# A change to a kernel

A Trainium2 kernel in raw Bass. Each change is traced through the code before it is run; then its result is given, and at the end why.

## The inputs

From the reference program:

~~~python
kernel_name = 'mk_dlrm_tower_d1_rec_r8_39d510'
~~~

The reference program's inputs, by name, type and shape:

~~~text
r_dense_features: float32 [512, 128]
ids: int32 [512, 26]
tbl_0: float32 [1250, 128]
tbl_1: float32 [1000, 128]
tbl_2: float32 [1000, 128]
tbl_3: float32 [125000, 128]
tbl_4: float32 [1250, 128]
tbl_5: float32 [12500, 128]
tbl_6: float32 [1250, 128]
tbl_7: float32 [12500, 128]
tbl_8: float32 [1250, 128]
tbl_9: float32 [1250, 128]
tbl_10: float32 [1250, 128]
tbl_11: float32 [1250, 128]
tbl_12: float32 [1000, 128]
tbl_13: float32 [1000, 128]
tbl_14: float32 [1000, 128]
tbl_15: float32 [12500, 128]
tbl_16: float32 [1250, 128]
tbl_17: float32 [1250, 128]
tbl_18: float32 [1000, 128]
tbl_19: float32 [1000, 128]
tbl_20: float32 [1250, 128]
tbl_21: float32 [12500, 128]
tbl_22: float32 [12500, 128]
tbl_23: float32 [12500, 128]
tbl_24: float32 [1000, 128]
tbl_25: float32 [1000, 128]
W_top1: float32 [607, 512]
b_top1: float32 [512]
W_top2: float32 [512, 256]
b_top2: float32 [256]
W_top3: float32 [256, 1]
~~~

## The kernel

This version passes the check below.

~~~python
from contextlib import ExitStack
import concourse.bass as bass
from concourse import mybir
F32 = mybir.dt.float32
F32R = mybir.dt.float32r
I32 = mybir.dt.int32
U32 = mybir.dt.uint32
ALU = mybir.AluOpType
ACT = mybir.ActivationFunctionType
def bass_dlrm_tower(nc, ids, dense, tables, small_ids, small_tables, w1_pairs, w1_dense, w2, params, out):
    P = 128
    B, D = dense.shape
    NT = len(tables)
    NL = len(small_tables)
    F = NT + NL + 1
    TILES = B // P
    SLOT = 32
    NS = P // SLOT
    NQ = P // NS
    HALF = (F - 1) // 2
    KP = w1_pairs.shape[0]
    NKP = w1_pairs.shape[1]
    H1 = w1_pairs.shape[2]
    H2 = w2.shape[2]
    J1, J2 = H1 // P, H2 // P
    GF = 4
    groups = [list(range(a, min(a + GF, NT))) for a in range(0, NT, GF)]
    NG = len(groups)
    QC = 8
    NCH = NQ // QC
    QB = 4
    KR = 125
    LK = [tbl.shape[0] // KR for tbl in small_tables]
    LKMAX = max(LK)
    RAW, OH = 3, 8
    assert all(k * KR == tbl.shape[0] for k, tbl in zip(LK, small_tables))
    def onehots_before(i):
        return sum(LK[:i])
    with ExitStack() as ctx:
        def sb(name, shape, dt=F32):
            return ctx.enter_context(nc.sbuf_tensor(name, shape, dt))
        def psum(name, shape):
            return ctx.enter_context(nc.psum_tensor(name, shape, F32))
        def sem(name):
            return ctx.enter_context(nc.semaphore(name))
        ids_sb = sb("ids_sb", [P, TILES, NT], I32)
        x_sb = sb("x_sb", [P, TILES, D])
        rows = sb("rows", [P, 2, NT, D])
        small_ids_sb = sb("small_ids_sb", [P, RAW, B], I32)
        table_sb = sb("table_sb", [P, RAW, LKMAX, D])
        table_hi = sb("table_hi", [P, 2, LKMAX, D], F32R)
        table_lo = sb("table_lo", [P, 2, LKMAX, D], F32R)
        onehot = sb("onehot", [P, OH, B], F32R)
        row_no_i = sb("row_no_i", [P, len(set(LK)), LKMAX], I32)
        row_no = sb("row_no", [P, len(set(LK)), LKMAX])
        ident = sb("ident", [P, P])
        featT = sb("featT", [P, TILES, NQ, NS, SLOT])
        xT = sb("xT", [P, TILES, P])
        gram = sb("gram", [P, 2, NQ, F])
        gramT = sb("gramT", [P, 2, F + HALF, SLOT])
        pairs = sb("pairs", [P, 2, F, HALF])
        pairsT = sb("pairsT", [P, 2, NKP, P])
        w1p_sb = sb("w1p_sb", [P, NKP, H1])
        w1d_sb = sb("w1d_sb", [P, 2, H1])
        w1x = sb("w1x", [P, H1])
        w2_sb = sb("w2_sb", [P, J1, H2])
        par_sb = sb("par_sb", [P, J1 + J2 + J2])
        h1T = sb("h1T", [P, 2, J1, P])
        h2T = sb("h2T", [P, 2, J2, P])
        y_sb = sb("y_sb", [1, P, TILES])
        tr_ps = psum("tr_ps", [P, 2, GF, P])
        gram_ps = psum("gram_ps", [P, 2, 2, 512])
        mlp_ps = psum("mlp_ps", [P, 2, 512])
        ids_in, x_in, w1p_in, w1d_in, w2_in, par_in = map(sem, (
            "ids_in", "x_in", "w1p_in", "w1d_in", "w2_in", "par_in"))
        rows_in = [[sem(f"rows_in_{t}_{g}") for g in range(NG)] for t in range(TILES)]
        ident_zero, ident_ready, pad_zero = sem("ident_zero"), sem("ident_ready"), sem("pad_zero")
        w1x_ready = sem("w1x_ready")
        table_in = [sem(f"table_in_{i}") for i in range(NL)]
        small_ids_in = [sem(f"small_ids_in_{i}") for i in range(NL)]
        iota_done, row_no_ready = sem("iota_done"), sem("row_no_ready")
        hi_ready, lo_ready, onehot_made = sem("hi_ready"), sem("lo_ready"), sem("onehot_made")
        onehot_used, lookup_stored = sem("onehot_used"), sem("lookup_stored")
        tr_done = sem("tr_done")
        dense_slot, tr_stored = sem("dense_slot"), sem("tr_stored")
        gram_done = sem("gram_done")
        diag_act, diag_dve = sem("diag_act"), sem("diag_dve")
        gramT_ready, pairs_ready = sem("gramT_ready"), sem("pairs_ready")
        pairsT_done, pairsT_ready = sem("pairsT_done"), sem("pairsT_ready")
        h1_done, h1_ready = sem("h1_done"), sem("h1_ready")
        h2_done, h2_ready = sem("h2_done"), sem("h2_ready")
        y_done, y_ready, y_out = sem("y_done"), sem("y_ready"), sem("y_out")
        LAST = TILES - 1
        def h1_block(t, j):
            if t == LAST:
                return (tr_ps[:, 0, 0, :], tr_ps[:, 1, 0, :], gram_ps[:, 0, 0, 0:P], gram_ps[:, 0, 1, 0:P])[j]
            return mlp_ps[:, j % 2, (j // 2) * P:(j // 2 + 1) * P]
        def turn(t, g):
            return 1 + t * NG + g
        block = ctx.enter_context(nc.Block())
        @block.sync
        def _(sp):
            def small_table(i):
                if i >= RAW:
                    sp.wait_ge(onehot_made, onehots_before(i - RAW + 1))
                src = small_tables[i].rearrange("(p k) d -> p k d", p=KR)
                for part in (slice(0, KR // 16 * 16), slice(KR // 16 * 16, KR)):
                    sp.dma_start(table_sb[part, i % RAW, 0:LK[i], :], src[part]).then_inc(table_in[i], 16)
                every = bass.AP(small_ids.tensor, small_ids[i:i + 1, :].offset, [[0, P], [1, B]])
                sp.dma_start(small_ids_sb[:, i % RAW, :], every).then_inc(small_ids_in[i], 16)
            sp.dma_start(ids_sb[:, :, :], ids.rearrange("(p t) f -> p t f", t=TILES)).then_inc(ids_in, 16)
            small_table(0)
            sp.dma_start(x_sb[:, :, :], dense.rearrange("(p t) d -> p t d", t=TILES)).then_inc(x_in, 16)
            for i in range(1, NL):
                small_table(i)
            sp.dma_start(par_sb[:, :], params).then_inc(par_in, 16)
            sp.dma_start(w1d_sb[:, :, :], w1_dense).then_inc(w1d_in, 16)
            sp.dma_start(w1p_sb[0:KP, :, :], w1_pairs).then_inc(w1p_in, 16)
            sp.dma_start(w2_sb[:, :, :], w2).then_inc(w2_in, 16)
            sp.wait_ge(y_ready, TILES)
            sp.dma_start(out.rearrange("(a p t) o -> a p (t o)", a=1, t=TILES), y_sb[:, :, :]).then_inc(y_out, 16)
            sp.wait_ge(y_out, 16)
        @block.gpsimd
        def _(pool):
            nc.gpsimd.memset(ident[:, :], 0.0).then_inc(ident_zero, 1)
            pool.wait_ge(ident_zero, 1)
            nc.gpsimd.affine_select(out=ident[:, :], in_=ident[:, :], compare_op=ALU.not_equal, fill=1.0,
                                    base=0, pattern=[[-1, P]], channel_multiplier=1).then_inc(ident_ready, 1)
            for m, n in enumerate(sorted(set(LK))):
                last = nc.gpsimd.iota(row_no_i[:, m, :], pattern=[[1, LKMAX]], base=0, channel_multiplier=n)
            last.then_inc(iota_done, 1)
            pool.wait_ge(ids_in, 16)
            for t in range(TILES):
                for g, fs in enumerate(groups):
                    if t >= 2:
                        pool.wait_ge(tr_done, turn(t - 2, g) + 1)
                    for f in fs:
                        pool.indirect_dma_start(
                            out=rows[:, t % 2, f, :], out_offset=None, in_=tables[f][:, :],
                            in_offset=bass.IndirectOffsetOnAxis(ap=ids_sb[:, t, f:f + 1].bitcast(U32), axis=0),
                        ).then_inc(rows_in[t][g], 16)
        def store_features(copy, t, g, n):
            fs = groups[g]
            src = tr_ps[:, n % 2, 0:len(fs), :].rearrange("d f (s q) -> d f s q", s=NS)
            dst = featT[:, t, :, :, 1 + fs[0]:2 + fs[-1]].rearrange("d q s f -> d f s q")
            return copy(dst, src)
        def store_diagonal(copy, t, c, s):
            src = gram_ps[SLOT * s:SLOT * (s + 1), (t * NCH + c) % 2, :, 0:QB * NS * F]
            src = src.rearrange("p b (q r g) -> p b q r g", q=QB, r=NS)[:, :, :, s, :]
            dst = gram[SLOT * s:SLOT * (s + 1), t % 2, c * QC:(c + 1) * QC, :]
            return copy(dst.rearrange("p (b q) g -> p b q g", q=QB), src)
        @block.scalar
        def _(act):
            def features(t, g):
                n = turn(t, g)
                act.wait_ge(tr_done, n + 1)
                store_features(nc.scalar.copy, t, g, n).then_inc(tr_stored, 1)
            def diagonals(t, c):
                act.wait_ge(gram_done, t * NCH + c + 1)
                if c == 0 and t >= 2:
                    act.wait_ge(gramT_ready, t - 1)
                for s in (0, 1):
                    last = store_diagonal(nc.scalar.copy, t, c, s)
                last.then_inc(diag_act, 1)
            def hidden1(t):
                if t >= 2:
                    act.wait_ge(h2_done, J2 * (t - 1))
                for j in range(J1):
                    act.wait_ge(h1_done, t * J1 + j + 1)
                    nc.scalar.activation(h1T[:, t % 2, j, :], h1_block(t, j), ACT.Relu,
                                         bias=par_sb[:, j:j + 1]).then_inc(h1_ready, 1)
            def hidden2(t):
                if t >= 2:
                    act.wait_ge(y_done, t - 1)
                for j in range(J2):
                    act.wait_ge(h2_done, t * J2 + j + 1)
                    nc.scalar.activation(h2T[:, t % 2, j, :], mlp_ps[:, j, 0:P], ACT.Relu,
                                         bias=par_sb[:, J1 + j:J1 + j + 1]).then_inc(h2_ready, 1)
            def result(t):
                act.wait_ge(y_done, t + 1)
                nc.scalar.copy(y_sb[0:1, :, t], mlp_ps[0:1, 0, 0:P]).then_inc(y_ready, 1)
            def high_part(i):
                act.wait_ge(table_in[i], 32)
                if i >= 2:
                    act.wait_ge(onehot_used, onehots_before(i - 1))
                nc.scalar.copy(table_hi[0:KR, i % 2, 0:LK[i], :],
                               table_sb[0:KR, i % RAW, 0:LK[i], :]).then_inc(hi_ready, 1)
            def store_lookup(i):
                act.wait_ge(onehot_used, onehots_before(i + 1))
                dst = featT[:, :, :, :, 1 + NT + i].rearrange("d t q s -> d t s q")
                src = gram_ps[:, i % 2, 0, :].rearrange("d (t s q) -> d t s q", t=TILES, s=NS)
                nc.scalar.copy(dst, src).then_inc(lookup_stored, 1)
            high_part(0)
            act.wait_ge(tr_done, 1)
            act.wait_ge(dense_slot, 1)
            nc.scalar.copy(xT[:, :, :], tr_ps[:, 0, :, :]).then_inc(tr_stored, 1)
            for i in range(NL):
                if i + 1 < NL:
                    high_part(i + 1)
                store_lookup(i)
                features(i // NG, i % NG)
            for g in range(NG):
                if turn(0, g) > NL:
                    features(0, g)
            act.wait_ge(par_in, 16)
            for t in range(TILES):
                for c in range(NCH):
                    diagonals(t, c)
                    if t >= 1:
                        if c == 1:
                            hidden1(t - 1)
                        if c == 2:
                            hidden2(t - 1)
                        if c == 3:
                            result(t - 1)
                if t + 1 < TILES:
                    for g in range(NG):
                        if turn(t + 1, g) > NL:
                            features(t + 1, g)
            hidden1(LAST)
            hidden2(LAST)
            result(LAST)
        @block.vector
        def _(dve):
            def diagonals(t, c):
                dve.wait_ge(gram_done, t * NCH + c + 1)
                for s in (2, 3):
                    last = store_diagonal(nc.vector.tensor_copy, t, c, s)
                last.then_inc(diag_dve, 1)
            def arrange_pairs(t):
                dve.wait_ge(diag_dve, NCH * (t + 1))
                dve.wait_ge(diag_act, NCH * (t + 1))
                src = gram[:, t % 2, :, :].rearrange("p q g -> p g q")
                nc.vector.transpose(gramT[:, t % 2, 0:F, :], src)
                nc.vector.transpose(gramT[:, t % 2, F:F + HALF, :], src[:, 0:HALF, :]).then_inc(gramT_ready, 1)
                dve.wait_ge(gramT_ready, t + 1)
                if t >= 2:
                    dve.wait_ge(pairsT_done, t - 1)
                flat = gramT[:, t % 2, :, :].rearrange("p g f -> p (g f)")
                diag = bass.AP(flat.tensor, flat.offset + SLOT, [list(flat.ap[0]), [SLOT + 1, F], [SLOT, HALF]])
                nc.vector.tensor_copy(pairs[:, t % 2, :, :], diag).then_inc(pairs_ready, 1)
            def pairs_turned(t):
                dve.wait_ge(pairsT_done, t + 1)
                if t >= 2:
                    dve.wait_ge(h1_done, J1 * (t - 1))
                nc.vector.tensor_copy(pairsT[0:KP, t % 2, :, :],
                                      mlp_ps[0:KP, 1, 0:NKP * P].rearrange("p (c b) -> p c b", c=NKP)
                                      ).then_inc(pairsT_ready, 1)
            def low_part(i):
                dve.wait_ge(hi_ready, i + 1)
                if i >= 2:
                    dve.wait_ge(onehot_used, onehots_before(i - 1))
                nc.vector.tensor_tensor(table_lo[0:KR, i % 2, 0:LK[i], :], table_sb[0:KR, i % RAW, 0:LK[i], :],
                                        table_hi[0:KR, i % 2, 0:LK[i], :].bitcast(F32),
                                        ALU.subtract).then_inc(lo_ready, 1)
            def onehots(i):
                dve.wait_ge(small_ids_in[i], 16)
                kind = sorted(set(LK)).index(LK[i])
                for k in range(LK[i]):
                    n = onehots_before(i) + k
                    if n >= OH:
                        dve.wait_ge(onehot_used, n - OH + 1)
                    nc.vector.tensor_scalar(onehot[0:KR, n % OH, :], small_ids_sb[0:KR, i % RAW, :],
                                            row_no[0:KR, kind, k:k + 1], None,
                                            ALU.is_equal).then_inc(onehot_made, 1)
            nc.vector.memset(featT[:, :, :, :, F:SLOT], 0.0).then_inc(pad_zero, 1)
            dve.wait_ge(iota_done, 1)
            nc.vector.tensor_copy(row_no[:, :, :], row_no_i[:, :, :]).then_inc(row_no_ready, 1)
            dve.wait_ge(row_no_ready, 1)
            dve.wait_ge(tr_done, 1)
            nc.vector.tensor_copy(featT[:, :, :, :, 0].rearrange("d t q s -> d t s q"),
                                  tr_ps[:, 0, :, :].rearrange("d t (s q) -> d t s q", s=NS)).then_inc(dense_slot, 1)
            for i in range(NL):
                low_part(i)
                onehots(i)
            dve.wait_ge(w1d_in, 16)
            nc.vector.tensor_tensor(w1x[:, :], w1d_sb[:, 0, :], w1d_sb[:, 1, :], ALU.add).then_inc(w1x_ready, 1)
            for t in range(TILES):
                for c in range(NCH):
                    diagonals(t, c)
                    if t >= 1 and c == 0:
                        pairs_turned(t - 1)
                arrange_pairs(t)
            pairs_turned(LAST)
        @block.tensor
        def _(pe):
            def turn_features(t, g):
                n = turn(t, g)
                pe.wait_ge(rows_in[t][g], 16 * len(groups[g]))
                if n >= 2:
                    pe.wait_ge(tr_stored, n - 1)
                for i, f in enumerate(groups[g]):
                    last = nc.tensor.transpose(tr_ps[:, n % 2, i, :], rows[:, t % 2, f, :], ident[:, :])
                last.then_inc(tr_done, 1)
            def gram_chunk(t, c):
                m = t * NCH + c
                if m >= 2:
                    pe.wait_ge(diag_act, m - 1)
                    pe.wait_ge(diag_dve, m - 1)
                for i in range(QC):
                    q = c * QC + i
                    four = featT[:, t, q, :, :]
                    dst = gram_ps[:, m % 2, i // QB, (i % QB) * NS * F:(i % QB + 1) * NS * F]
                    last = nc.tensor.matmul(dst.rearrange("p (s f) -> p s f", s=NS),
                                            four.rearrange("d s f -> d (s f)"), four[:, :, 0:F],
                                            start=True, stop=True)
                last.then_inc(gram_done, 1)
            def turn_pairs(t):
                pe.wait_ge(pairs_ready, t + 1)
                if t >= 1:
                    pe.wait_ge(h2_ready, J2 * t)
                flat = pairs[:, t % 2, :, :].rearrange("p f k -> p (f k)")
                for c in range(NKP):
                    last = nc.tensor.transpose(mlp_ps[0:KP, 1, c * P:(c + 1) * P], flat[:, c * KP:(c + 1) * KP],
                                               ident[:, :])
                last.then_inc(pairsT_done, 1)
            def layer1_dense(t, j):
                nc.tensor.matmul(h1_block(t, j), w1x[:, j * P:(j + 1) * P], xT[:, t, :], start=True, stop=False)
            def layer1(t):
                pe.wait_ge(pairsT_ready, t + 1)
                if 1 <= t < LAST:
                    pe.wait_ge(y_ready, t)
                for j in range(J1):
                    if t < LAST:
                        if j >= 2:
                            pe.wait_ge(h1_ready, t * J1 + j - 1)
                        layer1_dense(t, j)
                    for c in range(NKP):
                        last = nc.tensor.matmul(h1_block(t, j), w1p_sb[0:KP, c, j * P:(j + 1) * P],
                                                pairsT[0:KP, t % 2, c, :], start=False, stop=(c == NKP - 1))
                    last.then_inc(h1_done, 1)
            def layer2_product(t, j, c):
                last = nc.tensor.matmul(mlp_ps[:, j, 0:P], w2_sb[:, c, j * P:(j + 1) * P],
                                        h1T[:, t % 2, c, :], start=(c == 0), stop=(c == J1 - 1))
                if c == J1 - 1:
                    last.then_inc(h2_done, 1)
            def layer2(t):
                for j in range(J2):
                    pe.wait_ge(h1_ready, t * J1 + J1 - 1 + j)
                    for c in range(J1):
                        if j == 0 and c == J1 - 1:
                            pe.wait_ge(h1_ready, (t + 1) * J1)
                        layer2_product(t, j, c)
            def layer2_last(t):
                pe.wait_ge(y_ready, t)
                for c in range(J1):
                    pe.wait_ge(h1_ready, t * J1 + c + 1)
                    for j in range(J2):
                        layer2_product(t, j, c)
            def layer3(t):
                for c in range(J2):
                    pe.wait_ge(h2_ready, t * J2 + c + 1)
                    last = nc.tensor.matmul(mlp_ps[0:1, 0, 0:P], par_sb[:, J1 + J2 + c:J1 + J2 + c + 1],
                                            h2T[:, t % 2, c, :], start=(c == 0), stop=(c == J2 - 1))
                last.then_inc(y_done, 1)
            def lookup(i):
                if i >= 2:
                    pe.wait_ge(lookup_stored, i - 1)
                pe.wait_ge(lo_ready, i + 1)
                for k in range(LK[i]):
                    n = onehots_before(i) + k
                    pe.wait_ge(onehot_made, n + 1)
                    nc.tensor.matmul(gram_ps[:, i % 2, 0, :], table_hi[0:KR, i % 2, k, :], onehot[0:KR, n % OH, :],
                                     start=(k == 0), stop=False)
                    nc.tensor.matmul(gram_ps[:, i % 2, 0, :], table_lo[0:KR, i % 2, k, :], onehot[0:KR, n % OH, :],
                                     start=False, stop=(k == LK[i] - 1)).then_inc(onehot_used, 1)
            pe.wait_ge(ident_ready, 1)
            pe.wait_ge(x_in, 16)
            for t in range(TILES):
                last = nc.tensor.transpose(tr_ps[:, 0, t, :], x_sb[:, t, :], ident[:, :])
            last.then_inc(tr_done, 1)
            for i in range(NL):
                lookup(i)
                turn_features(i // NG, i % NG)
            for g in range(NG):
                if turn(0, g) > NL:
                    turn_features(0, g)
            pe.wait_ge(pad_zero, 1)
            pe.wait_ge(lookup_stored, NL)
            pe.wait_ge(w1x_ready, 1)
            pe.wait_ge(w1p_in, 16)
            pe.wait_ge(w2_in, 16)
            pe.wait_ge(par_in, 16)
            for t in range(TILES):
                pe.wait_ge(tr_stored, turn(t, NG - 1) + 1)
                for c in range(NCH):
                    gram_chunk(t, c)
                    if t >= 1:
                        if c == 0:
                            turn_pairs(t - 1)
                        if c == 1:
                            layer1(t - 1)
                        if c == 2:
                            layer2(t - 1)
                        if c == 3:
                            layer3(t - 1)
                if t + 1 < TILES:
                    for g in range(NG):
                        if turn(t + 1, g) > NL:
                            turn_features(t + 1, g)
            pe.wait_ge(diag_act, NCH * TILES - 1)
            pe.wait_ge(diag_dve, NCH * TILES - 1)
            for j in range(J1):
                layer1_dense(LAST, j)
            turn_pairs(LAST)
            layer1(LAST)
            layer2_last(LAST)
            layer3(LAST)
def kernel(**inputs):
    import numpy as np
    import concourse.bacc as bacc
    from concourse.bass_utils import run_bass_kernel_spmd
    P = 128
    NT = 26
    SMALL = 8
    F = NT + 1
    HALF = (F - 1) // 2
    D = inputs["r_dense_features"].shape[1]
    w1 = np.asarray(inputs["W_top1"])
    H1 = w1.shape[1]
    H2 = inputs["W_top2"].shape[1]
    by_size = sorted(range(NT), key=lambda f: inputs[f"tbl_{f}"].shape[0])
    small, large = sorted(by_size[:SMALL]), sorted(by_size[SMALL:])
    slots = [0] + [1 + f for f in large + small]
    place = np.zeros((F, F), np.int64)
    iu, ju = np.triu_indices(F, k=1)
    place[iu, ju] = place[ju, iu] = D + np.arange(len(iu))
    order = np.array([place[slots[f], slots[(f + k) % F]] for f in range(F) for k in range(1, HALF + 1)])
    KP = F * HALF // 3
    w1_pairs = w1[order].reshape(3, KP, H1).transpose(1, 0, 2)
    w1_dense = np.stack([w1[0:D], w1[D + len(iu):]], axis=1)
    w2 = np.asarray(inputs["W_top2"]).reshape(-1, P, H2).transpose(1, 0, 2)
    params = np.concatenate([np.asarray(inputs[k]).reshape(-1, P).T for k in ("b_top1", "b_top2", "W_top3")], axis=1)
    ids = np.asarray(inputs["ids"])
    B = ids.shape[0]
    small_ids = ids[:, small].reshape(P, B // P, SMALL).transpose(2, 1, 0).reshape(SMALL, B)
    data = {"ids": ids[:, large], "small_ids": small_ids, "dense": inputs["r_dense_features"], "w1_pairs": w1_pairs,
            "w1_dense": w1_dense, "w2": w2, "params": params}
    data.update({f"tbl_{i}": inputs[f"tbl_{i}"] for i in range(NT)})
    nc = bacc.Bacc("TRN2", target_bir_lowering=False, num_devices=1)
    arrays, aps = {}, {}
    for name, a in data.items():
        a = np.ascontiguousarray(a)
        arrays[f"in_{name}"] = a
        aps[name] = nc.dram_tensor(f"in_{name}", a.shape, mybir.dt.from_np(a.dtype), kind="ExternalInput").ap()
    out = nc.dram_tensor("out_y", (B, 1), F32, kind="ExternalOutput").ap()
    bass_dlrm_tower(nc, aps["ids"], aps["dense"], [aps[f"tbl_{i}"] for i in large],
                    aps["small_ids"], [aps[f"tbl_{i}"] for i in small], aps["w1_pairs"], aps["w1_dense"], aps["w2"], aps["params"], out)
    r = run_bass_kernel_spmd(nc, [arrays], core_ids=[0])
    return r.results[0]["out_y"]
~~~

## The check

Each version is built for the chip and then run in the instruction-level simulator with its race detector on. The run must end, and the outputs must be finite and agree with the reference within bounds. A version can fail by a data race, a semaphore race, a deadlock, NaN or inf, wrong values, a read of memory that it has not written, or a refusal by the build. The simulator fills memory that was never written with NaN and refuses most reads of bytes that still belong to an earlier tile. The race detector takes semaphore waits and drains, with what follows from them, as order. Queue order serves between TensorE's matmuls and transposes, except in the row-tile case below; on another engine it does not order a compute instruction's write after an earlier compute instruction's read, whatever the distance. It also counts as data races, when nothing orders them, two engines on one PSUM bank and 32-partition quadrant, reads included; two matmuls from different row tiles of one tiling mode into one bank and quadrant; and two Pool instructions in which different Q7 cores both read or both write the same 16 partitions, the cores being counted from each operand's start partition. A wait on an engine's compute instruction covers its earlier compute instructions. Most reads of SBUF or PSUM bytes last written under another tensor's name are refused, padding included.

## Change 1, to the kernel above

~~~diff
--- before.py
+++ after.py
@@ -33,6 +33,7 @@
     LK = [tbl.shape[0] // KR for tbl in small_tables]
     LKMAX = max(LK)
     RAW, OH = 3, 8
+    assert LK[0] <= OH
     assert all(k * KR == tbl.shape[0] for k, tbl in zip(LK, small_tables))
     def onehots_before(i):
         return sum(LK[:i])
@@ -82,7 +83,7 @@
         hi_ready, lo_ready, onehot_made = sem("hi_ready"), sem("lo_ready"), sem("onehot_made")
         onehot_used, lookup_stored = sem("onehot_used"), sem("lookup_stored")
         tr_done = sem("tr_done")
-        dense_slot, tr_stored = sem("dense_slot"), sem("tr_stored")
+        tr_stored = sem("tr_stored")
         gram_done = sem("gram_done")
         diag_act, diag_dve = sem("diag_act"), sem("diag_dve")
         gramT_ready, pairs_ready = sem("gramT_ready"), sem("pairs_ready")
@@ -91,6 +92,7 @@
         h2_done, h2_ready = sem("h2_done"), sem("h2_ready")
         y_done, y_ready, y_out = sem("y_done"), sem("y_ready"), sem("y_out")
         LAST = TILES - 1
+        BEFORE_PAIRS = 2
         def h1_block(t, j):
             if t == LAST:
                 return (tr_ps[:, 0, 0, :], tr_ps[:, 1, 0, :], gram_ps[:, 0, 0, 0:P], gram_ps[:, 0, 1, 0:P])[j]
@@ -103,15 +105,16 @@
             def small_table(i):
                 if i >= RAW:
                     sp.wait_ge(onehot_made, onehots_before(i - RAW + 1))
+                every = bass.AP(small_ids.tensor, small_ids[i:i + 1, :].offset, [[0, P], [1, B]])
+                sp.dma_start(small_ids_sb[:, i % RAW, :], every).then_inc(small_ids_in[i], 16)
                 src = small_tables[i].rearrange("(p k) d -> p k d", p=KR)
                 for part in (slice(0, KR // 16 * 16), slice(KR // 16 * 16, KR)):
                     sp.dma_start(table_sb[part, i % RAW, 0:LK[i], :], src[part]).then_inc(table_in[i], 16)
-                every = bass.AP(small_ids.tensor, small_ids[i:i + 1, :].offset, [[0, P], [1, B]])
-                sp.dma_start(small_ids_sb[:, i % RAW, :], every).then_inc(small_ids_in[i], 16)
             sp.dma_start(ids_sb[:, :, :], ids.rearrange("(p t) f -> p t f", t=TILES)).then_inc(ids_in, 16)
             small_table(0)
+            small_table(1)
             sp.dma_start(x_sb[:, :, :], dense.rearrange("(p t) d -> p t d", t=TILES)).then_inc(x_in, 16)
-            for i in range(1, NL):
+            for i in range(2, NL):
                 small_table(i)
             sp.dma_start(par_sb[:, :], params).then_inc(par_in, 16)
             sp.dma_start(w1d_sb[:, :, :], w1_dense).then_inc(w1d_in, 16)
@@ -191,13 +194,15 @@
                 src = gram_ps[:, i % 2, 0, :].rearrange("d (t s q) -> d t s q", t=TILES, s=NS)
                 nc.scalar.copy(dst, src).then_inc(lookup_stored, 1)
             high_part(0)
-            act.wait_ge(tr_done, 1)
-            act.wait_ge(dense_slot, 1)
-            nc.scalar.copy(xT[:, :, :], tr_ps[:, 0, :, :]).then_inc(tr_stored, 1)
             for i in range(NL):
                 if i + 1 < NL:
                     high_part(i + 1)
                 store_lookup(i)
+                if i == 0:
+                    act.wait_ge(tr_done, 1)
+                    nc.scalar.copy(featT[:, :, :, :, 0].rearrange("d t q s -> d t s q"),
+                                   tr_ps[:, 0, :, :].rearrange("d t (s q) -> d t s q", s=NS))
+                    nc.scalar.copy(xT[:, :, :], tr_ps[:, 0, :, :]).then_inc(tr_stored, 1)
                 features(i // NG, i % NG)
             for g in range(NG):
                 if turn(0, g) > NL:
@@ -206,17 +211,14 @@
             for t in range(TILES):
                 for c in range(NCH):
                     diagonals(t, c)
-                    if t >= 1:
-                        if c == 1:
-                            hidden1(t - 1)
-                        if c == 2:
-                            hidden2(t - 1)
-                        if c == 3:
-                            result(t - 1)
-                if t + 1 < TILES:
-                    for g in range(NG):
-                        if turn(t + 1, g) > NL:
-                            features(t + 1, g)
+                for g in range(NG if t < LAST else 0):
+                    if turn(t + 1, g) > NL:
+                        features(t + 1, g)
+                    if g == BEFORE_PAIRS + 1:
+                        hidden1(t)
+                if t < LAST:
+                    hidden2(t)
+                    result(t)
             hidden1(LAST)
             hidden2(LAST)
             result(LAST)
@@ -267,10 +269,9 @@
             dve.wait_ge(iota_done, 1)
             nc.vector.tensor_copy(row_no[:, :, :], row_no_i[:, :, :]).then_inc(row_no_ready, 1)
             dve.wait_ge(row_no_ready, 1)
-            dve.wait_ge(tr_done, 1)
-            nc.vector.tensor_copy(featT[:, :, :, :, 0].rearrange("d t q s -> d t s q"),
-                                  tr_ps[:, 0, :, :].rearrange("d t (s q) -> d t s q", s=NS)).then_inc(dense_slot, 1)
-            for i in range(NL):
+            onehots(0)
+            low_part(0)
+            for i in range(1, NL):
                 low_part(i)
                 onehots(i)
             dve.wait_ge(w1d_in, 16)
@@ -278,10 +279,8 @@
             for t in range(TILES):
                 for c in range(NCH):
                     diagonals(t, c)
-                    if t >= 1 and c == 0:
-                        pairs_turned(t - 1)
                 arrange_pairs(t)
-            pairs_turned(LAST)
+                pairs_turned(t)
         @block.tensor
         def _(pe):
             def turn_features(t, g):
@@ -356,21 +355,29 @@
             def lookup(i):
                 if i >= 2:
                     pe.wait_ge(lookup_stored, i - 1)
+                pe.wait_ge(hi_ready, i + 1)
+                bank = gram_ps[:, i % 2, 0, :]
+                def product(part, k, n, **group):
+                    return nc.tensor.matmul(bank, part[0:KR, i % 2, k, :], onehot[0:KR, n % OH, :], **group)
+                if i == 0:
+                    for k in range(LK[0]):
+                        pe.wait_ge(onehot_made, k + 1)
+                        product(table_hi, k, k, start=(k == 0), stop=False)
                 pe.wait_ge(lo_ready, i + 1)
                 for k in range(LK[i]):
                     n = onehots_before(i) + k
-                    pe.wait_ge(onehot_made, n + 1)
-                    nc.tensor.matmul(gram_ps[:, i % 2, 0, :], table_hi[0:KR, i % 2, k, :], onehot[0:KR, n % OH, :],
-                                     start=(k == 0), stop=False)
-                    nc.tensor.matmul(gram_ps[:, i % 2, 0, :], table_lo[0:KR, i % 2, k, :], onehot[0:KR, n % OH, :],
-                                     start=False, stop=(k == LK[i] - 1)).then_inc(onehot_used, 1)
-            pe.wait_ge(ident_ready, 1)
-            pe.wait_ge(x_in, 16)
-            for t in range(TILES):
-                last = nc.tensor.transpose(tr_ps[:, 0, t, :], x_sb[:, t, :], ident[:, :])
-            last.then_inc(tr_done, 1)
+                    if i > 0:
+                        pe.wait_ge(onehot_made, n + 1)
+                        product(table_hi, k, n, start=(k == 0), stop=False)
+                    product(table_lo, k, n, start=False, stop=(k == LK[i] - 1)).then_inc(onehot_used, 1)
             for i in range(NL):
                 lookup(i)
+                if i == 0:
+                    pe.wait_ge(ident_ready, 1)
+                    pe.wait_ge(x_in, 16)
+                    for t in range(TILES):
+                        last = nc.tensor.transpose(tr_ps[:, 0, t, :], x_sb[:, t, :], ident[:, :])
+                    last.then_inc(tr_done, 1)
                 turn_features(i // NG, i % NG)
             for g in range(NG):
                 if turn(0, g) > NL:
@@ -385,19 +392,16 @@
                 pe.wait_ge(tr_stored, turn(t, NG - 1) + 1)
                 for c in range(NCH):
                     gram_chunk(t, c)
-                    if t >= 1:
-                        if c == 0:
-                            turn_pairs(t - 1)
-                        if c == 1:
-                            layer1(t - 1)
-                        if c == 2:
-                            layer2(t - 1)
-                        if c == 3:
-                            layer3(t - 1)
-                if t + 1 < TILES:
-                    for g in range(NG):
-                        if turn(t + 1, g) > NL:
-                            turn_features(t + 1, g)
+                for g in range(NG if t < LAST else 0):
+                    if turn(t + 1, g) > NL:
+                        turn_features(t + 1, g)
+                    if g == BEFORE_PAIRS:
+                        turn_pairs(t)
+                    if g == BEFORE_PAIRS + 1:
+                        layer1(t)
+                if t < LAST:
+                    layer2(t)
+                    layer3(t)
             pe.wait_ge(diag_act, NCH * TILES - 1)
             pe.wait_ge(diag_dve, NCH * TILES - 1)
             for j in range(J1):
@@ -412,7 +416,7 @@
     from concourse.bass_utils import run_bass_kernel_spmd
     P = 128
     NT = 26
-    SMALL = 8
+    SMALL = 6
     F = NT + 1
     HALF = (F - 1) // 2
     D = inputs["r_dense_features"].shape[1]
~~~

### Trace

1. Hunks in diff order.
- `assert LK[0] <= OH` is new.
- `dense_slot` is removed. `BEFORE_PAIRS = 2` is added.
- In `small_table`, the `small_ids_sb` DMA moves ahead of the two `table_sb` DMAs. `small_table(1)` moves ahead of the `x_sb` DMA.
- ACT: the featT dense-slot copy and the `xT` copy come after `store_lookup(0)`. `hidden1`, `hidden2` and `result` move out of the chunk loop into and after the features loop.
- DVE: the dense copy is gone. `onehots(0)` now precedes `low_part(0)`. `pairs_turned(t)` directly follows `arrange_pairs(t)`.
- PE: `lookup(0)` runs all its hi products before its lo products, and the x transposes follow it. The MLP stages move behind the gram chunks of their tile.
- Host: `SMALL = 6`.

2. Sizes. With `SMALL = 6`, NT = 20, NL = 6 and F = 20 + 6 + 1 = 27. There are five groups of four, so NG = 5. The lookup bank of 512 columns is split by `(t s q)` with 128 per tile, so TILES = 4. `turn(t, g)` is 1 + 5t + g. `rows` grows by 2·2·128·4 = 2048 bytes per partition at D = 128, and `ids_sb` by 32. The six smallest tables are among the former eight, so the divisibility assert holds. LK[0] is 1000 // 125 = 8, so the new assert holds.

3. Do the interleaved turns stay aligned? PE and ACT run `i // NG, i % NG` for i = 0..5: (0,0) to (0,4), then (1,0), which are turns 1 to 6. The later filter `turn(t + 1, g) > NL` skips turn 6 and takes 7 to 10 for tile 1. Neither queue omits or repeats a turn. At t+1 = 1, g = 0 is skipped, but the tests at g == 2 and g == 3 lie outside that `if`, so `turn_pairs(0)` and `layer1(0)` still run.

4. tr_ps. The x transposes fill slot 0 and raise `tr_done` to 1. Turn 1 uses slot 1 with no `tr_stored` wait. Turn 2 uses slot 0 and waits `tr_stored` >= 1, the increment on the xT copy. The dense featT copy is an earlier ACT instruction, and that wait covers it. With both readers on ACT, dropping `dense_slot` loses no order. The first gram waits `tr_stored` >= 6, which also covers featT slot 0.

5. Could `lookup(0)` at the front deadlock? PE waits `hi_ready` >= 1 (ACT `high_part(0)`, which needs only `table_in[0]` >= 32). It then waits `onehot_made` >= k+1 (DVE `onehots(0)`, which needs `small_ids_in[0]`). With LK[0] <= 8, no `n >= OH` wait is met in `onehots(0)`. DVE then runs `low_part(0)` after `hi_ready`, and PE goes on. Before ACT waits for `tr_done` it needs `high_part(1)` and `store_lookup(0)`, and both can complete. There is no cycle.

6. Accumulation in `lookup(0)`. Bank `gram_ps[:, 0, 0, :]` gets start=True at hi k = 0 only; all others have start=False and the last lo has stop. `onehot_used` rises on lo product k, after hi product k in the PE queue, so one-hot slot reuse is still covered. For i > 0 the order is hi then lo per k, as before.

7. Slot reuse of `table_sb`. Who protects slot 0 when table 3 arrives? SP executes `sp.wait_ge(onehot_made, onehots_before(i - RAW + 1))` with i = 3, RAW = 3: `onehots_before(1)` = LK[0]. It then issues `small_ids_sb[:, 0, :]` and `table_sb[part, 0, 0:LK[3], :]`. Slot 0's readers for table 0 are `high_part(0)` on ACT (`table_sb[0:KR, 0, 0:LK[0], :]`) and `low_part(0)` on DVE, which reads the same bytes.

8. Before the change, DVE ran `low_part(0)` and then `onehots(0)`. The LK[0]-th increment of `onehot_made` came behind `low_part(0)`, which itself waited on `hi_ready` >= 1, so one wait covered both readers. Now the code says `onehots(0)` then `low_part(0)`. `onehots(0)` waits only on `small_ids_in[0]`, behind `row_no_ready`. `onehot_made` therefore reaches LK[0] with `low_part(0)` still to come and with no relation to `hi_ready`.

9. Is there another order? SP's stream ahead of `small_table(3)` holds the DMAs for ids, tables 0 and 1, x and table 2, none of which waits. `lo_ready`, `hi_ready` and `onehot_used` never appear on SP. `low_part(0)` does not wait on anything table 3 raises, so the reverse order does not exist either. The DMA write of table 3 into slot 0 is unordered with the ACT read and the DVE read. Both touch partitions 0 to 124 and at least k = 0, so they overlap. Even the table 0 DMA's completion is not known to SP at that wait; the Trainium skill's DMA page says that DMAs on the same queue are not ordered in their writes without a completion-semaphore wait.

10. Does it extend to later tables? For i = 4 the wait is `onehots_before(2)`, whose increments come from `onehots(1)`, after `low_part(1)` on DVE. Slot 1 is covered. The same goes for i = 5. By then `low_part(0)` is covered too, but the table 3 DMA has already been issued. `small_ids_sb` slot 0 is covered, since its reader is `onehots(0)` itself.

11. The moved MLP stages. `turn_pairs(0)` waits `pairs_ready` >= 1; DVE gets there after the four diagonals and `arrange_pairs(0)`. DVE's `pairs_turned(0)` needs `pairsT_done` from PE at g == 2, which depends on ACT features and not on later DVE work. `layer1(0)` at g == 3 waits `pairsT_ready` and, for j = 2, `h1_ready` >= 1. ACT reaches `hidden1(0)` after features g = 3, whose `tr_done` PE raised before `layer1`. No cycle forms.

12. mlp_ps banks. `layer1` writes bank j % 2 after `pairsT_ready`, so DVE's read of bank 1 is over. j = 2 and 3 wait for ACT's reads of j = 0 and 1. `layer2` j = 0 waits for three reads and j = 1 for all four. `layer3` waits `h2_ready` before bank 0. `layer1(1)` waits `y_ready` >= 1. `turn_pairs(t)` waits `h2_ready` >= J2·t for bank 1. For the last tile the waits on `diag_act` and `diag_dve` of 15 cover chunk 14 in gram slot 0. These places close.

13. Weighing. The certain finding is the lost cover of `table_sb` slot 0: the wait guarding the table 3 load counts increments that now come ahead of `low_part(0)` and independently of `high_part(0)`. The absence of order holds on every schedule. A NaN or wrong value would need a particular timing and ranks behind it. The forecast is a data race between the DMA of table 3 and the reads of table 0.

Verdict before the run: it fails with a data race (chance of passing: 4 in 100).

### Result

The version failed with a data race.

~~~text
RaceCondition: Single-core race (core 0)
WRITE(table_sb) without proper synchronization with prior op READ(table_sb) which is DVE instruction #11, but this WRITE is only synchronized with DVE instructions through #10. The current op is SDMA packets on HWDGE queue of SP (qSPDynamicHW) engines 0,1,2,3,4,5,6,7,8,9,10,11,12,13,14,15 (#12 on engine 0).
Prior Instruction I-541 : DVE TensorTensor wait:S[hi_ready]>=1 out=[dt.float32r@table_lo_set:[[2048, 125], [1, 1024]]] in=[dt.float32@table_sb_set:[[3072, 125], [1, 1024]], dt.float32@table_hi_set:[[2048, 125], [1, 1024]]] op=AluOpType.subtract  update:S[lo_ready]++1
Current Instruction I-65 :  SP DMACopy out=[dt.float32@table_sb_set:[[3072, 112], [1, 1024]]] in=[dt.float32@in_tbl_13_set:[[1024, 112], [1, 1024]]] queue=qSPDynamicHW mode=Copy oob_is_err=True cce_op=AluOpType.bypass single_packet=False ant_dge_precooked=True  update:S[table_in_3]+=16
~~~

## Trying a fix

Step 8 found this fault. DVE #1 and #2 are `memset` and the `row_no` copy, #3 to #10 eight `onehots(0)` compares, #11 `low_part(0)`. I-65 is table 3's 112-partition load. SP must also wait for `lo_ready`, which follows `hi_ready` and covers both readers.

~~~diff
--- before.py
+++ after.py
@@ -106,4 +106,5 @@
                 if i >= RAW:
                     sp.wait_ge(onehot_made, onehots_before(i - RAW + 1))
+                    sp.wait_ge(lo_ready, i - RAW + 1)
                 every = bass.AP(small_ids.tensor, small_ids[i:i + 1, :].offset, [[0, P], [1, B]])
                 sp.dma_start(small_ids_sb[:, i % RAW, :], every).then_inc(small_ids_in[i], 16)
~~~

For table 3 SP waits for `lo_ready` >= 1, raised by `low_part(0)` after `high_part(0)`; `onehot_made` still guards `small_ids_sb`. Tables 4 and 5 get counts 2 and 3. Of SP's loads, these readers need only ones already issued, so no cycle forms. No memory is added. The moved MLP stages never ran past this race and could hide another fault, but their bank and slot waits close on recounting, so a pass is likely. Chance of passing: 91 in 100.

The patched version passed the check.

The run found no race, deadlock or wrong value in the simulator; the patched version was not run on a chip. The added wait cures the fault and keeps the whole change. It gives up the overlap of table 3's load with the reads of table 0. It also stands ahead of the `small_ids_sb` DMA for table 3, which `onehot_made` alone already guards, and so holds that DMA back without need. For tables 4 and 5 the wait adds no needed order, since `onehots(1)` and `onehots(2)` already follow their low parts. No other place shows the slip.

## Why change 1 failed

A DMA may refill a slot only after waits or drains that imply the end of every compute engine's read of its old contents; the check's rule on data races and the code decide this. Before the change, `low_part(0)` ahead of `onehots(0)` gave the one-hot count that meaning.

A chip can be harmed too: by the Trainium skill's DMA page, a DMA's semaphore waits happen only on the issuing sequencer, before dispatch, so table 3 could land before or during those reads.

The trace in hindsight. The forecast before the run was right, and steps 7 and 8 decided it. The recount agrees: NG = 5 for 20 large tables, the first gram wait is 6, and the last waits are 15. Step 10's limit to table 3 also holds.

The message bears out LK[0] = 8, so `assert LK[0] <= OH` holds with equality. The patched version also bears out the no-deadlock findings of steps 5 and 11 in the simulator. The ACT half of step 9 is sound from the code, but the message names only the DVE read.

To carry over. When a change reorders instructions on one engine, list every semaphore wait elsewhere that counted the later instruction to cover the earlier one.
